# A change to a kernel

A Trainium2 kernel in raw Bass. Each change is traced through the code before it is run; then its result is given, and at the end why.

## The inputs

From the reference program:

~~~python
kernel_name = 'mk_adaln_d2_jaxref_r4_15f364'
~~~

The reference program's inputs, by name, type and shape:

~~~text
L0_attn_x: float32 [2, 1024, 512]
L0_attn_Wk: float32 [64, 512]
L0_attn_Wv: float32 [64, 512]
L0_attn_Wq: float32 [64, 512]
L0_attn_Wa_w: float32 [64, 512]
L0_attn_Wa_b: float32 [64]
L0_attn_lam: float32 [64]
L0_attn_norm_w: float32 [64]
L0_attn_Wo: float32 [512, 64]
L0_ffn_w_gate_up: float32 [4096, 512]
L0_ffn_w_proj: float32 [512, 2048]
L0_c: float32 [2, 512]
L0_wmod: float32 [512, 3072]
L1_attn_time_decay: float32 [512]
L1_attn_time_first: float32 [512]
L1_attn_time_mix_key: float32 [1, 1, 512]
L1_attn_time_mix_value: float32 [1, 1, 512]
L1_attn_time_mix_receptance: float32 [1, 1, 512]
L1_attn_Wk: float32 [512, 512]
L1_attn_Wv: float32 [512, 512]
L1_attn_Wr: float32 [512, 512]
L1_attn_Wo: float32 [512, 512]
L1_ffn_wq_gate: int32 [1408, 512]
L1_ffn_s_gate: float32 [1408]
L1_ffn_wq_up: int32 [1408, 512]
L1_ffn_s_up: float32 [1408]
L1_ffn_wq_down: int32 [512, 1408]
L1_ffn_s_down: float32 [512]
L1_c: float32 [2, 512]
L1_wmod: float32 [512, 3072]
~~~

## The kernel

This version passes the check below. Parts that the changes do not touch are left out, as marked.

~~~python
from contextlib import ExitStack
import math
import concourse.bass as bass
from concourse import mybir
F32 = mybir.dt.float32
BF16 = mybir.dt.bfloat16
F16 = mybir.dt.float16
I32 = mybir.dt.int32
ALU = mybir.AluOpType
ACT = mybir.ActivationFunctionType
AX = mybir.AxisListType
P = 128
B, S, D = 2, 1024, 512
KD = D // P
NS = 64
TG = 512
NJ = TG // P
NG = B * S // TG
GB = S // TG
NT = B * S // P
NC = S // P
# ... lines 22 to 31 left out
HS = 16.0
TOP, TINY = 2.0 ** 14, 1e-18
CODES = KD * 2 * H1 + M1 * D
CODE_PARTS = 32
ORDER = (0, 2, 1, 3)
SHARED = KD * (TG + 1) + 3 * KD * TG + KD * TG + 4 * KD * P + 8 * TG
PAIRS, DOWN_PAIRS = KD * H0 // D, M0 // 2
SECTIONS = [(a, j) for a in range(2) for j in range(6)]
KIND = {0: 0, 1: 1, 3: 2, 4: 3}
GATE_ROWS = [n for n, (_, j) in enumerate(SECTIONS) if j not in KIND]
EARLY_SECTIONS = 5
WSTEPS = 7
# ... lines 44 to 46 left out
class Count:
    def __init__(self, eng, sem, start=0):
        self.eng, self.sem, self.start, self.n = eng, sem, start, 0
    def did(self, ins):
        ins.then_inc(self.sem, 1)
        self.n += 1
    def settle(self):
        self.eng.wait_ge(self.sem, self.start + self.n)
# ... lines 55 to 61 left out
def finish_section(nc, dve, c, keep, n, src, done, mark):
    a, j = SECTIONS[n]
    if j in KIND:
        kind = KIND[j]
        one, scale = (1.0 if kind in (1, 3) else 0.0), (HS if kind >= 2 else 1.0)
# ... lines 67 to 81 left out
    ins = nc.vector.scalar_tensor_tensor(dst, sgn, -1.0, dst, ALU.add, ALU.mult)
    if (a, j) == (1, 5):
        c.link(ins)
        ins = nc.vector.tensor_tensor(dst, dst, keep["sdown"][:].unsqueeze(2).broadcast_to([P, KD, B]), ALU.mult)
    return ins
def head(nc, dram, keep, scan, sems, whole, ctx):
# ... lines 88 to 91 left out
    def sem(name):
        sems[name] = whole.enter_context(nc.semaphore(name))
        return sems[name]
    ident, ones, groupmean, modv, bmax = keep["ident"], keep["ones"], keep["groupmean"], keep["modv"], keep["bmax"]
# ... lines 96 to 119 left out
    lprev, be, kt = upin, z, sq
# ... lines 121 to 138 left out
    py = [pcum[:, 2 * NJ * NS - (B - b) * NS:2 * NJ * NS - (B - b - 1) * NS] for b in range(B)]
# ... lines 140 to 142 left out
    x_in = [sem(f"x_in{i}") for i in range(2)]
# ... lines 144 to 147 left out
        sem(n) for n in ("consts", "act_steps", "c_silu", "lam_sig", "dve_steps"))
    mod_ps, mod_out, row_out, mod_row, mod_kept = (
        sem(n) for n in ("mod_ps", "mod_out", "row_out", "mod_row", "mod_kept"))
    var_ready, rstd_ready, xn_ready = sem("var_ready"), sem("rstd_ready"), sem("xn_ready")
    t_full, h_ready, proj = sem("t_full"), sem("h_ready"), sem("proj")
    z_ready, tanh_z, sq_ready, norm_ready, inorm_ready = (
        sem(n) for n in ("z_ready", "tanh_z", "sq_ready", "norm_ready", "inorm_ready"))
    v_out, kq_ready, la_ready, alpha_ready, cum_ready, lp_ready, exps_ready, tilde_ready, bt_kept = (
        sem(n) for n in ("v_out", "kq_ready", "la_ready", "alpha_ready", "cum_ready", "lp_ready", "exps_ready",
                         "tilde_ready", "bt_kept"))
# ... lines 158 to 188 left out
    def _(sp):
        def load_x(u):
            g = ORDER[u]
            if u >= 2:
                sp.wait_ge(t_full, (u - 2) * KD + KD)
            sp.dma_start(x[:, u % 2], dram["x"][g * TG:(g + 1) * TG, :].rearrange("(j p) d -> p j d", p=P)
                         ).then_inc(x_in[u % 2], 16)
# ... lines 196 to 283 left out
    def _(act):
        def cast(q, i):
# ... lines 286 to 289 left out
            if i < 2:
                kind, dst, scale = ((ACT.Abs, wabs, 2.0), (ACT.Sign, wsgn, 1.0))[i]
# ... lines 292 to 294 left out
        def modulated(u, k):
            b = ORDER[u] // GB
            act.wait_ge(t_full, u * KD + k + 1)
            if k == 0:
                act.wait_ge(mod_out, 2)
                if u:
                    act.wait_ge(proj, u)
            nc.scalar.activation(hT[:, k], pt[k % 2][:], ACT.Identity, scale=modv[:, 1, k, b:b + 1],
                                 bias=modv[:, 0, k, b:b + 1]).then_inc(h_ready, 1)
# ... lines 304 to 422 left out
    def _(pe):
# ... lines 424 to 442 left out
        def feature_major(u, k):
            if k == 0:
                pe.wait_ge(xn_ready, u * NJ + NJ)
            if k >= 2:
                pe.wait_ge(h_ready, u * KD + k - 1)
            elif u and k == 0:
                pe.wait_ge(h_ready, u * KD - 1)
                if u >= 2:
                    pe.wait_ge(kt_out, 2 * NJ)
            elif u:
                pe.wait_ge(h_ready, u * KD)
                if u >= 2:
                    pe.wait_ge(l_out, 2 * NJ)
            for j in range(NJ):
                t = nc.tensor.transpose(pt[k % 2][:, j * P:(j + 1) * P], x[:, u % 2, j, k * P:(k + 1) * P], ident[:])
            t.then_inc(t_full, 1)
# ... lines 459 to 605 left out
    def _(dve):
# ... lines 607 to 618 left out
        def norm_rows(u, j):
            if j == 0:
                dve.wait_ge(rstd_ready, u + 1)
                if u:
                    dve.wait_ge(xn_ready, u * NJ)
                c.link(nc.vector.scalar_tensor_tensor(nmr[:], mv[:, :, 0], -1.0, rstd[:, u % 2], ALU.mult, ALU.mult))
            nc.vector.tensor_scalar(x[:, u % 2, j], x[:, u % 2, j], rstd[:, u % 2, j:j + 1], nmr[:, j:j + 1],
                                    ALU.mult, ALU.add).then_inc(xn_ready, 1)
# ... lines 627 to 665 left out
        def tilted(u, i):
# ... lines 667 to 670 left out
            if i < 2:
                ins = nc.vector.tensor_tensor(kt[u % 2][:, :, i], chunk(scan["kq"], u)[:, :, i], upin[u % 2], ALU.mult)
            elif i == 2:
                if u >= 2:
                    dve.wait_ge(kt_full, (u - 1) * NJ)
                ins = nc.vector.tensor_tensor(qy[u % 2][:], chunk(scan["kq"], u)[:, :, 1], up[u % 2], ALU.mult)
            else:
# ... lines 678 to 680 left out
                ins = nc.vector.tensor_tensor(bt[u % 2][:], chunk(scan["kq"], u)[:, :, 0], be[u % 2], ALU.mult)
# ... lines 682 to 695 left out
        def ternary(q, i):
            if (q, i) != (0, 0):
                dve.wait_ge(w_steps, number[q, i] - 1)
            wt, scale = keep["wt"][:, 2 * q:2 * q + 2], wscale[:, q % 2]
# ... lines 700 to 703 left out
            elif i == 2:
                ins = nc.vector.tensor_tensor(whash[:], scale, wabs[:, q % 2], ALU.is_lt)
            elif i == 3:
                dve.wait_ge(w_cast, 3 * q + 2)
                ins = nc.vector.tensor_tensor(whash[:], whash[:], wsgn[:, q % 2], ALU.mult)
            elif i == 4:
                ins = nc.vector.tensor_tensor(whash[:], whash[:], scale, ALU.mult)
            elif i == 5:
                dve.wait_ge(w_cast, 3 * q + 3)
                ins = nc.vector.tensor_tensor(whash[:], whash[:], wt, ALU.subtract)
            else:
                ins = nc.vector.tensor_tensor(wt, wt, whash[:], ALU.add)
# ... lines 716 to 869 left out
GENERAL = ("started", "rows_ready", "cols_full", "cols_ready", "beta_ready", "h_ready", "read_full", "e_ready", "err_full",
           "gate_ready", "w_ready", "diag_ready", "spread_full", "decay_ready", "y_full", "y_out", "back_full", "back_out")
def general_scan(nc, keep, scan, mem, banks, signals, ctx):
# ... lines 873 to 881 left out
    diag, yT = part(NS, P), part(NS, P)
# ... lines 883 to 885 left out
    at = {signals[n][0]: signals[n][1] for n in GENERAL}
    block = ctx.enter_context(nc.Block())
    @block.vector
    def _(dve):
        with dve.If(dve.value_load(keep["settled"][:]) == 0):
# ... lines 891 to 894 left out
            with dve.Fori(0, NT) as n:
# ... lines 896 to 905 left out
                with dve.Fori(0, P) as t:
# ... lines 907 to 918 left out
                    nc.vector.tensor_scalar(diag[:], keep["ident"][0:NS, :], w[:], None, ALU.mult
                                            ).then_inc(diag_ready, 1)
# ... lines 921 to 925 left out
                    nc.vector.tensor_copy(yT[:, bass.ds(t, 1)], p_y[0:NS, 0:1]).then_inc(y_out, 1)
                dve.wait_ge(back_full, at[back_full] + n + 1)
                nc.vector.tensor_copy(keep["y"][:, bass.ds(n, 1)].rearrange("p o d -> p (o d)"), p_back[:, 0:NS]
                                      ).then_inc(back_out, 1)
            dve.wait_ge(back_out, at[back_out] + NT)
    @block.scalar
    def _(act):
        with act.If(act.value_load(keep["settled"][:]) == 0):
            with act.Fori(0, NT) as n:
                with act.Fori(0, P) as t:
                    act.wait_ge(err_full, at[err_full] + n * P + t + 1)
                    nc.scalar.activation(gate[:], p_err[0:NS, 0:1], ACT.Tanh, scale=0.5 / SURPRISE).then_inc(gate_ready, 1)
    @block.tensor
    def _(pe):
        with pe.If(pe.value_load(keep["settled"][:]) == 0):
            ident, ones = keep["ident"], keep["ones"]
            with pe.Fori(0, NT) as n:
                pe.wait_ge(rows_ready, at[rows_ready] + n + 1)
# ... lines 944 to 946 left out
                with pe.Fori(0, P) as t:
                    s = n * P + t
                    pe.wait_ge(cols_ready, at[cols_ready] + n + 1)
                    pe.wait_ge(h_ready, at[h_ready] + s + n + 1)
                    nc.tensor.matmul(p_read[:, 0:2], h[:], cols[:, 0:2, bass.ds(t, 1)].rearrange("p k o -> p (k o)"),
                                     start=True, stop=True).then_inc(read_full, 1)
                    pe.wait_ge(e_ready, at[e_ready] + s + 1)
                    nc.tensor.matmul(p_err[:, 0:1], e[:, 1:2].broadcast_to([NS, P]), e[:, 1:2],
                                     start=True, stop=True).then_inc(err_full, 1)
                    pe.wait_ge(diag_ready, at[diag_ready] + s + 1)
                    nc.tensor.matmul(p_spread[:, 0:P], ones[0:NS, :], diag[:], start=True, stop=True
                                     ).then_inc(spread_full, 1)
                    pe.wait_ge(h_ready, at[h_ready] + s + n + 2)
                    nc.tensor.matmul(p_y[:, 0:1], h[:], cols[:, 1, bass.ds(t, 1)], start=True, stop=True
                                     ).then_inc(y_full, 1)
                pe.wait_ge(y_out, at[y_out] + (n + 1) * P)
                nc.tensor.matmul(p_back[:, 0:NS], yT[:], ident[0:NS, 0:NS], start=True, stop=True).then_inc(back_full, 1)
def groups(nc, dram, keep, scan, shared, sems, ctx):
# ... lines 965 to 968 left out
    def sem(name):
        return ctx.enter_context(nc.semaphore(name))
    ident, ones, modv, gates, bmax = keep["ident"], keep["ones"], keep["modv"], keep["gates"], keep["bmax"]
    wdecay, first, mix = keep["wdecay"], keep["first"], keep["mix"]
    h16 = [sb(f"h16_{i}", [P, 2, KD, TG], F16) for i in range(2)]
    th, hid, parts16 = sb("th", [P, TG]), sb("hid", [P, 2, TG]), sb("parts16", [P, 3, 2, TG], F16)
    sqh, acc, tmp = sb("sqh", [P, 2, TG]), sb("acc", [P, TG]), sb("tmp", [P, 2, TG])
# ... lines 976 to 982 stand in the diff
    nmr, ysum = sb("g_nmr", [P, NJ]), sb("g_ysum", [P, NJ])
    bnd, fac, wmax1 = sb("bnd", [P, 8]), sb("fac", [P, 8]), sb("wmax1", [P, CODE_PARTS])
    taken_shared = [0]
    def part(*shape):
# ... lines 987 to 991 left out
    hm = part(KD, TG + 1)
    xmix = part(3, KD, TG)
    rw = part(KD, TG)
    w1 = part(4, KD, P)
    kd, vv, ea, eb, fa, fb, den, rt = (part(TG) for _ in range(8))
    run, num = hm[:, 0:3], hm[:, 3, 0:TG]
# ... lines 998 to 1000 left out
    wmod = [xs[2 + i] for i in range(2)]
    CUT = CODES // CODE_PARTS
    flat = xs[3][:].rearrange("p j d -> p (j d)")
# ... lines 1004 to 1012 left out
    pg = [pb(f"g_g{i}", [P, TG]) for i in range(2)]
    pd = [pb(f"g_d{j}", [P, TG]) for j in range(NJ)]
    po = [pb(f"g_o{i}", [P, TG]) for i in range(2)]
    x_in = [sem(f"gx_in{i}") for i in range(NG)]
    w1_in = [sem(f"w1_in{i}") for i in range(4)]
    codes_in, codes_kept = [sem(f"codes_in{i}") for i in range(2)], [sem(f"codes_kept{i}") for i in range(2)]
    codes_out, wi_in, wo_in, out_done = sem("codes_out"), sem("wi_in"), sem("wo_in"), sem("out_done")
    gate_full, up_full, th_ready, gate_free, up_free = (
# ... lines 1021 to 1026 stand in the diff
    h_ready, hl_ready = sem("gh_ready"), sem("hl_ready")
    edge_ready, pre_ready, xm_ready = sem("edge_ready"), sem("pre_ready"), sem("xm_ready")
    v_free, r_free = sem("v_free"), sem("r_free")
    d_ready, relu_ready, e_out, f_out, f_free, run_ready, rw_ready = (
        sem(n) for n in ("d_ready", "relu_ready", "e_out", "f_out", "f_free", "run_ready", "rw_ready"))
# ... lines 1032 to 1037 left out
    ROUNDS, CHUNKS, CASTS, TERNARY = HC * R, HC, 3 * PAIRS, WSTEPS * PAIRS
# ... lines 1039 to 1043 left out
    ATT = [54 + 56 * i for i in range(NG)]
    SUMS = [3 * M0 * (i + 1) + 1 for i in range(NG)]
    SPLIT = M0 + 1
    CODES_FROM, CODES_TILES = SPLIT, 22
    BOUND = 3 * (CODES_FROM + CODES_TILES) + 3
# ... lines 1049 to 1058 stand in the diff
        else:
            n, odd = divmod(q - 1, 2)
            n += len(PREFIX_STEPS)
        return (HC + n // (R + 1), n % (R + 1)) if 0 <= n < STEPS and not odd else None
# ... lines 1063 to 1076 left out
        t -= NG * M0
        return 1, t // M1, t % M1, NG + t // M1
    def first_tile(f):
        return M0 * f if f <= NG else NG * M0 + M1 * (f - NG)
# ... lines 1081 to 1087 stand in the diff
    def wait_full(eng, *key):
        eng.wait_ge(side_full[use[key] % 2], use[key] // 2 + 1)
    def wait_freed(eng, *key):
        eng.wait_ge(side_free[use[key] % 2], use[key] // 2 + 1)
    def bank(*key):
        return po[use[key] % 2]
    def freed(*key):
# ... lines 1095 to 1100 stand in the diff
        def take(*key):
            n = use[key] = len(use)
            if n >= 2:
                pe.wait_ge(side_free[n % 2], n // 2)
            return po[n % 2], side_full[n % 2]
        def feature_major(key, k):
            n = norm_no[key]
            dst, full = take(key, k)
            if k == 0:
                pe.wait_ge(xn_ready, n * NJ + NJ)
            for j in range(NJ):
                t = nc.tensor.transpose(dst[:, j * P:(j + 1) * P], xn[:, j, k * P:(k + 1) * P], ident[:])
# ... lines 1113 to 1119 stand in the diff
        def attention(i, j):
# ... lines 1121 to 1130 stand in the diff
                mm = nc.tensor.matmul(dst[:, i * P:(i + 1) * P], bmax[:, first + i:first + i + 1].broadcast_to([P, P]), ident[:],
                                      start=True, stop=True)
            mm.then_inc(full, 1)
        def scan_unit(n, r):
            w = scan["w"]
            if r < R:
# ... lines 1137 to 1139 left out
                elif n > HC:
                    wait_freed(pe, "h", n - 1)
                for b in range(B):
                    t = b * NC + n
                    for kind in range(2):
# ... lines 1145 to 1148 left out
                        at = (2 * b + kind) * NS
# ... lines 1150 to 1160 left out
            for b in range(B):
                t, at = b * NC + n, b * NS
# ... lines 1163 to 1166 left out
        def settled():
            dst, full = take("ok")
            pe.wait_ge(ok_ready, 2)
            nc.tensor.transpose(dst[0:1, 0:P], okp[:, 3:4], ident[:]).then_inc(full, 1)
# ... lines 1171 to 1190 left out
        def sums(f):
# ... lines 1192 to 1194 left out
            for j in range(NJ):
                for i, rows in enumerate((acc, sqh[:, (M0 - 1) % 2])):
# ... lines 1197 to 1208 left out
        def mixed_out(i, j):
            dst, full = take("o", i, j)
            if j == 0:
                pe.wait_ge(wo_in, i * 16 + 16)
                pe.wait_ge(rw_ready, (i + 1) * KD)
            for k in range(KD):
# ... lines 1215 to 1231 stand in the diff
                    mean(p, d + 3)
        def side(q):
            if scan_step(q):
                scan_unit(*scan_step(q))
# ... lines 1236 to 1241 left out
            if q == SETTLED_AT + 2:
                settled()
            for f in range(1, 2 * NG):
                c = q - PREP[f]
                if f < NG:
                    if c == 4:
                        y_transposes(f)
# ... lines 1249 to 1267 left out
        def projected(t, i):
# ... lines 1269 to 1275 left out
            for s in range(2):
                for k in range(KD):
                    if m == 0 and i == 0:
                        pe.wait_ge(hl_ready if s else h_ready, f * KD + k + 1)
# ... lines 1280 to 1282 left out
        def product(t):
# ... lines 1284 to 1288 left out
            for j in range(NJ):
                if m == 0:
                    pe.wait_ge(pd_free, f * NJ + j + 1)
# ... lines 1292 to 1294 left out
                if done:
                    mm.then_inc(pd_full, 1)
# ... lines 1297 to 1311 left out
    def vector_program(dve, tiles):
        c.eng = adds.eng = dve
        def root_of(key, src, scale, add):
            n = root_no[key] = len(root_no)
            ins = nc.vector.tensor_scalar(var[:, n], src, scale, add, ALU.mult, ALU.add)
            if key[0] == "sums":
                ins.then_inc(freed(*key), 1)
# ... lines 1319 to 1321 left out
        def wait_root(key):
            dve.wait_ge(rstd_ready, root_no[key] + 1)
            return rstd[:, root_no[key]]
        def add_to(x, j):
            adds.did(nc.vector.tensor_tensor(x[:, j], x[:, j], tmp[:, j % 2], ALU.add))
        def norm_stats(i, j):
            adds.settle()
            c.did(nc.vector.bn_stats(stats[:, j], xs[i][:, j]))
        def norm_sums(key):
            c.settle()
            nc.vector.memset(taken[:], 0.0)
            for j in range(NJ):
                c.did(nc.vector.bn_aggr(mv[:, j], stats[:, j]))
            c.settle()
            root_of(key, mv[:, :, 1], 1.0, EPS_LN)
# ... lines 1337 to 1343 stand in the diff
                                        ALU.mult, ALU.add).then_inc(xn_ready, 1)
        def y_squares(i):
            y = keep["y"][:, ORDER[i] * NJ:(ORDER[i] + 1) * NJ]
            if i:
                dve.wait_ge(hl_ready, i * KD)
            c.link(nc.vector.tensor_tensor(ysq, y, y, ALU.mult))
            c.link(nc.vector.tensor_reduce(ysum[:], ysq, AX.X, ALU.add))
            root_of(("yT", i), ysum[:], 1.0 / NS, EPS_RMS0)
        def y_rows(i):
            root = wait_root(("yT", i))
            nc.vector.tensor_tensor(yn, keep["y"][:, ORDER[i] * NJ:(ORDER[i] + 1) * NJ],
                                    root.unsqueeze(2).broadcast_to([P, NJ, NS]), ALU.mult).then_inc(y_ready, 1)
        def attended(i, j, row, *key):
            wait_full(dve, *key)
            if (i, j, row) == (0, 0, 2):
                dve.wait_ge(gates_in, 3 * 16)
            adds.settle()
            nc.vector.tensor_tensor(tmp[:, j % 2], bank(*key)[:], gates[:, row, ORDER[i] // GB], ALU.mult
# ... lines 1362 to 1390 stand in the diff
            if layer:
                ins = nc.vector.tensor_tensor(tmp[:, j % 2], pd[j][:], row, ALU.mult)
            else:
                root = wait_root(("sums", f))
                ins = nc.vector.scalar_tensor_tensor(tmp[:, j % 2], pd[j][:], root[:, j:j + 1], row, ALU.mult, ALU.mult)
            ins.then_inc(pd_free, 1)
        def residual(f, half):
            for j in (2 * half, 2 * half + 1):
                gated(f, j)
            for j in (2 * half, 2 * half + 1):
                dve.wait_ge(pd_free, (f + 1) * NJ + j + 1)
                add_to(xs[f % NG], j)
                block_no[f, j] = adds.n
            add_no[f] = adds.n
        def scan_evac(n, r):
            wait_full(dve, "res", n, r)
            src = bank("res", n, r)[:, 0:2 * B * NS].rearrange("p (b k d) -> p b k d", b=B, k=2)
            if r == 0:
                ins = nc.vector.tensor_tensor(scan["base"], scan_v[:, :, n:n + 1].broadcast_to([P, B, 2, NS]), src, ALU.subtract)
            else:
                ins = nc.vector.tensor_tensor(scan["res"], scan["base"], src, ALU.subtract)
            ins.then_inc(freed("res", n, r), 1)
        def weighted(n, r):
# ... lines 1414 to 1421 left out
            for b in range(B):
                ins = nc.vector.scalar_tensor_tensor(scan["w"][:, b, s % 2], src[:, b, 0], sur[:, b:b + 1], src[:, b, 0],
                                                     ALU.mult, ALU.add)
            ins.then_inc(w_ready, 1)
        def states(n):
# ... lines 1427 to 1434 left out
            for b in range(B):
                t = b * NC + n
                ins = nc.vector.scalar_tensor_tensor(scan["state"][:, b, 1 - n % 2], bank("h", n)[0:NS, b * NS:(b + 1) * NS],
                                                     gh[:, t:t + 1], scan["kept"][:, b], ALU.mult, ALU.add)
            ins.then_inc(freed("h", n), 1)
# ... lines 1440 to 1469 left out
        def ternary(p, i):
            wt, at = keep["wt"][:, 2 * (PAIRS + p):2 * (PAIRS + p) + 2], TERNARY + (WSTEPS - 2) * p
# ... lines 1472 to 1478 left out
            if i == 2:
                for half in range(2):
                    wait_freed(dve, "mean", p, half)
                ins = nc.vector.tensor_tensor(whash, wscale, wabs, ALU.is_lt)
            elif i == 3:
                dve.wait_ge(w_cast, CASTS + 3 * p + 2)
                ins = nc.vector.tensor_tensor(whash, whash, wsgn, ALU.mult)
            elif i == 4:
                ins = nc.vector.tensor_tensor(whash, whash, wscale, ALU.mult)
            elif i == 5:
                dve.wait_ge(w_cast, CASTS + 3 * p + 3)
                ins = nc.vector.tensor_tensor(whash, whash, wt, ALU.subtract)
            else:
                ins = nc.vector.tensor_tensor(wt, wt, whash, ALU.add)
# ... lines 1493 to 1569 left out
        def maxima(i, m):
# ... lines 1571 to 1578 left out
            nc.vector.tensor_tensor(kd[:], kd[:], run[:, 0, 0:TG], ALU.subtract).then_inc(d_ready, 1)
# ... lines 1580 to 1585 left out
        def denominators(i, m):
            b = ORDER[i] // GB
            c.link(nc.vector.tensor_tensor_scan(run[:, 2, 1:TG + 1], ea[:], eb[:], state[:, b, 2, m:m + 1], ALU.mult, ALU.add))
            nc.vector.tensor_copy(state[:, b, :, m:m + 1], run[:, :, TG:TG + 1]).then_inc(run_ready, 1)
        def outputs(i, m, step):
            n = i * KD + m
            if step == 0:
                dve.wait_ge(f_out, n + 1)
                c.did(nc.vector.tensor_tensor(num, fa[:], run[:, 1, 0:TG], ALU.mult))
                c.did(nc.vector.tensor_tensor(vv[:], fb[:], vv[:], ALU.mult))
            elif step == 1:
                c.did(nc.vector.tensor_tensor(den[:], fa[:], run[:, 2, 0:TG], ALU.mult))
                c.settle()
                nc.vector.tensor_tensor(num, num, vv[:], ALU.add).then_inc(v_free, 1)
                nc.vector.tensor_tensor(den[:], den[:], fb[:], ALU.add).then_inc(f_free, 1)
            elif step < 4:
                dve.wait_ge(f_free, n + 1)
                part = den[:, (step - 2) * TG // 2:(step - 1) * TG // 2]
                c.did(nc.vector.reciprocal(part, part))
            else:
# ... lines 1606 to 1608 left out
                c.settle()
                dve.wait_ge(r_free, n + 1)
                if i and m == 0:
                    wait_full(dve, "o", i - 1, NJ - 1)
# ... lines 1613 to 1634 stand in the diff
                first_bounds()
        def side(q):
            for f in range(1, NG):
                j = q - PREP[f] - 7
# ... lines 1639 to 1648 left out
            if q in (SETTLED_AT, SETTLED_AT + 2):
                settled((q - SETTLED_AT) // 2)
# ... lines 1651 to 1732 left out
    def scalar_program(act, tiles):
        def y_columns(i):
            wait_full(act, "yT", i)
            nc.scalar.activation(ynT, bank("yT", i)[0:NS, :], ACT.Copy, scale=keep["normw"][:]).then_inc(freed("yT", i), 1)
        def modulated(f, k):
            key, (layer, i) = ("x", f), divmod(f, NG)
            b, n = ORDER[i] // GB, f * KD + k
# ... lines 1740 to 1751 stand in the diff
            if i and k == 0:
                act.wait_ge(rw_ready, i * KD)
            nc.scalar.activation(hm[:, k, 1:TG + 1], bank(key, k)[:], ACT.Identity, scale=modv[:, 5, k, b:b + 1],
                                 bias=modv[:, 4, k, b:b + 1]).then_inc(freed(key, k), 1)
        def earlier(i, w, k):
# ... lines 1757 to 1762 left out
            nc.scalar.activation(xmix[:, w, k], hm[:, k, 0:TG], ACT.Copy, scale=omix[:, w, k:k + 1]).then_inc(pre_ready, 1)
        def code(p):
# ... lines 1765 to 1768 left out
            nc.scalar.activation(codes16[:, p % 2], codes[:, p % 2], ACT.Copy, bias=-128.0).then_inc(codes_out, 1)
        def surprise(n, r):
# ... lines 1771 to 1776 left out
            nc.scalar.activation(sur, err, ACT.Tanh, scale=0.5 / SURPRISE).then_inc(gated_ready, 1)
        def kept_state(n):
            if n > HC:
                wait_freed(act, "h", n - 1)
            for b in range(B):
                ins = nc.scalar.activation(scan["kept"][:, b], scan["state"][:, b, n % 2], ACT.Copy,
                                           scale=g1[:, b * NC + n:b * NC + n + 1])
            ins.then_inc(kept_ready, 1)
        def outputs(n):
# ... lines 1786 to 1793 left out
            nc.scalar.activation(keep["y"][:].rearrange("p (b n) d -> p b n d", b=B)[:, :, n],
                                 bank("y", n)[:, 0:B * NS].rearrange("p (b d) -> p b d", b=B), ACT.Copy).then_inc(freed("y", n), 1)
# ... lines 1796 to 1804 left out
        def section_row(n):
            wait_full(act, "row", n)
            nc.scalar.activation(wmod[(n - EARLY_SECTIONS) % 2][0:B, 0], bank("row", n)[0:B, :], ACT.Copy
                                 ).then_inc(freed("row", n), 1)
        def cast(p, i):
# ... lines 1810 to 1813 left out
            dst, kind, scale = ((wabs, ACT.Abs, 2.0), (wsgn, ACT.Sign, 1.0),
                                (keep["wt"][:, 2 * (PAIRS + p):2 * (PAIRS + p) + 2], ACT.Copy, 1.0))[i]
            nc.scalar.activation(dst, wraw[:, p % 2], kind, scale=scale).then_inc(w_cast, 1)
# ... lines 1817 to 1820 left out
        def gate_tanh(t):
            layer, _, m, _ = place(t)
            act.wait_ge(gate_full, t + 1)
            scale = keep["sgate1"][:, m:m + 1] if layer else 0.5 / HS
            nc.scalar.activation(th[:], pg[0][:], ACT.Tanh, scale=scale).then_inc(th_ready, 1)
        def high_part(t):
# ... lines 1827 to 1830 left out
            nc.scalar.activation(parts16[:, t % 3, 0], hid[:, t % 2], ACT.Copy).then_inc(hi_ready, 1)
            if layer == 0:
# ... lines 1833 to 1836 left out
                nc.scalar.activation(sqh[:, m % 2], hid[:, t % 2], ACT.Square).then_inc(sq_ready, 1)
        def evacuated(i, m, w):
# ... lines 1839 to 1841 left out
            if w < 2:
                nc.scalar.activation((kd, vv)[w][:], bank(*key)[:], ACT.Copy).then_inc(freed(*key), 1)
            else:
                nc.scalar.activation(rt[:], bank(*key)[:], ACT.Tanh, scale=0.5).then_inc(freed(*key), 1)
        def slacks(i, m):
# ... lines 1847 to 1849 left out
            nc.scalar.activation(eb[:], kd[:], ACT.Relu, scale=-1.0, bias=wdecay[:, m:m + 1]).then_inc(relu_ready, 1)
            nc.scalar.activation(ea[:], kd[:], ACT.Relu, bias=ndecay[:, m:m + 1]).then_inc(relu_ready, 1)
            nc.scalar.activation(fa[:], kd[:], ACT.Relu, bias=first[:, m:m + 1]).then_inc(relu_ready, 1)
            nc.scalar.activation(fb[:], kd[:], ACT.Relu, scale=-1.0, bias=nfirst[:, m:m + 1]).then_inc(relu_ready, 1)
        def exponentials(i, m):
            act.wait_ge(relu_ready, (i * KD + m + 1) * 4)
            nc.scalar.activation(eb[:], eb[:], ACT.Exp, scale=-1.0)
            nc.scalar.activation(ea[:], ea[:], ACT.Exp, scale=-1.0).then_inc(e_out, 1)
# ... lines 1858 to 1869 stand in the diff
            n, stage = section_part(q)
            if EARLY_SECTIONS <= n < len(SECTIONS) and stage == 0:
                section_row(n)
            down_casts(q)
            for f in range(1, 2 * NG):
                s = q - PREP[f]
                if f < NG:
                    if s == 4:
                        y_columns(f)
                    s -= 10
                if 6 <= s < 6 + KD:
                    modulated(f, s - 6)
# ... lines 1882 to 1906 left out
    def pool_program(pool, tiles):
        def root(*key):
# ... lines 1909 to 1911 left out
            if key[0] == "sums":
                wait_freed(pool, *key)
            else:
                pool.wait_ge(var_ready, var_no[key])
# ... lines 1916 to 1922 stand in the diff
            _, _, m, f = place(t)
            pool.wait_ge(sq_ready, t + 1)
            if m == 1:
                if f:
                    wait_full(pool, "sums", f - 1)
                nc.gpsimd.tensor_tensor(acc[:], sqh[:, 0], sqh[:, 1], ALU.add).then_inc(acc_ready, 1)
            else:
                pool.wait_ge(acc_ready, f * ADDS + m - 1)
                nc.gpsimd.tensor_tensor(acc[:], acc[:], sqh[:, m % 2], ALU.add).then_inc(acc_ready, 1)
        def side(q):
            for f in range(1, 2 * NG):
                s = q - PREP[f]
                if f < NG:
                    if s == 0:
                        root("yT", f)
                    if s == 11:
                        root("x", f)
# ... lines 1940 to 1944 left out
            if q in SUMS:
                root("sums", SUMS.index(q))
            for i in range(NG):
                if q == ATT[i] - 1:
                    root("y", i)
        if tiles.start == 0:
            nc.gpsimd.memset(power[:], -0.5).then_inc(pool_steps, 1)
            pool.wait_ge(pool_steps, 1)
            root("yT", 0)
            root("x", 0)
# ... lines 1955 to 1959 left out
            if t < NG * M0 and 1 <= t % M0 < M0 - 1:
                squares(t)
            side(3 * t + 2)
    def sync_program(sp, tiles):
# ... lines 1964 to 1969 stand in the diff
            sp.dma_start(dram["out"][g * TG + j * P:g * TG + (j + 1) * P, :], xs[i][:, j]).then_inc(out_done, 16)
        def store_x(i):
            g = ORDER[i]
            sp.wait_ge(added, add_no[NG + i])
            sp.dma_start(dram["out"][g * TG:(g + 1) * TG, :].rearrange("(j p) d -> p j d", p=P), xs[i][:]
                         ).then_inc(out_done, 16)
        def load_w1(n):
# ... lines 1977 to 1979 left out
            sp.dma_start(w1[:, n % 4], dram["w1"][m][:, w]).then_inc(w1_in[n % 4], 16)
        def load_wo(i):
            wait_full(sp, "kvr", i, KD - 1, 0)
            sp.dma_start(wo, dram["wo1"].rearrange("(k p) n -> p k n", p=P)).then_inc(wo_in, 16)
        def load_codes(p):
            if p >= 2:
                sp.wait_ge(codes_out, p - 1)
            sp.dma_start(codes[:, p % 2], dram["codes"][:, p * CUT:(p + 1) * CUT]).then_inc(codes_in[p % 2], 16)
        def store_codes(p):
            sp.wait_ge(codes_out, p + 1)
            sp.dma_start(dram["codes16"][:, p * CUT:(p + 1) * CUT], codes16[:, p % 2]).then_inc(codes_kept[p % 2], 16)
# ... lines 1991 to 1996 left out
        def load_down():
            wait_product(sp, M0 * (NG - 1) + M1 - 1)
            sp.dma_start(wdown1[:, 0:M1], dram["codes16"][:, KD * 2 * H1:].rearrange("p (m n) -> p m n", n=D)).then_inc(wi_in, 16)
        def load_raw(p):
# ... lines 2001 to 2003 left out
            sp.dma_start(wraw[:, p % 2], dram["wt"][2 * q:2 * q + 2].rearrange("o p n -> p o n")).then_inc(wraw_in[p % 2], 16)
        def load_wmod(n):
# ... lines 2006 to 2008 left out
            sp.dma_start(wmod[i % 2][:], dram[f"wmod{a}"][:, j * D:(j + 1) * D].rearrange("(k p) n -> p k n", p=P)
                         ).then_inc(wmod_in[i % 2], 16)
        def gate_row(n):
            i = GATE_ROWS.index(n)
            sp.wait_ge(row_out, i + 1)
            for b in range(B):
                sp.dma_start(dram["rows"][i, b].rearrange("(f p) -> p f", p=P), keep["gcol"][:, i % 2, b * KD:(b + 1) * KD],
                             allow_slow_non_contiguous=True).then_inc(row_kept, 16)
            sp.wait_ge(row_kept, 16 * B * (i + 1))
            sp.dma_start(gates[:, i], dram["rows"][i].rearrange("b n -> (b n)").partition_broadcast(P)).then_inc(gates_in, 16)
        def side(q):
# ... lines 2020 to 2022 left out
            n, stage = section_part(q)
            if EARLY_SECTIONS <= n < len(SECTIONS):
                if stage == 1 and n + 2 < len(SECTIONS):
                    load_wmod(n + 2)
# ... lines 2027 to 2037 stand in the diff
            load_codes(1)
            load_x(2)
            for n in range(4):
                load_w1(n)
        for t in tiles:
# ... lines 2043 to 2050 left out
            if t == CODES_FROM + CODES_TILES:
# ... lines 2052 to 2054 left out
                load_x(3)
# ... lines 2056 to 2107 left out
def build(nc, dram):
    with ExitStack() as whole:
        def sb(name, shape, dt=F32):
            return whole.enter_context(nc.sbuf_tensor(name, shape, dt))
        keep = {
            "ident": sb("ident", [P, P]), "ones": sb("ones", [P, P]), "groupmean": sb("groupmean", [P, P], BF16),
            "normw": sb("normw", [NS, 1]), "wo0": sb("wo0", [NS, D]), "csilu": sb("csilu", [P, 2, KD, B]),
            "sgate1": sb("sgate1", [P, M1]), "sgu1": sb("sgu1", [P, M1]), "wdecay": sb("wdecay", [P, KD]),
            "first": sb("first", [P, KD]), "mix": sb("mix", [P, 3, KD]), "modv": sb("modv", [P, 8, KD, B]),
            "sdown": sb("sdown", [P, KD]), "gcol": sb("gcol", [P, 4, KD * B]), "okay": sb("okay", [P, NT + 8]),
            "gates": sb("gates", [P, 4, B, D]), "y": sb("y", [P, NT, NS]), "settled": sb("settled", [1, 1], I32),
# ... lines 2119 to 2146 left out
        dram["rows"] = nc.dram_tensor("gate_rows", (len(GATE_ROWS), B, D), F32).ap()
        dram["codes16"] = nc.dram_tensor("codes_f16", (P, CODES), F16).ap()
# ... lines 2149 to 2151 left out
        with ExitStack() as ctx:
            mem = ctx.enter_context(nc.sbuf_tensor("gs_mem", [P, 1536], F32))
            banks = [ctx.enter_context(nc.psum_tensor(f"gs_p{i}", [P, TG], F32)) for i in range(6)]
            signals = {n: (whole.enter_context(nc.semaphore(f"gs_{n}")), 0) for n in GENERAL}
# ... lines 2156 to 2158 left out
def kernel(**inputs):
# ... lines 2160 to 2188 left out
    dram, fed = {}, {}
    for name in _INS:
        v = _np.ascontiguousarray(arrays[name])
        fed[f"in_{name}"] = v
        dram[name] = nc.dram_tensor(f"in_{name}", v.shape, _mybir.dt.from_np(v.dtype), kind="ExternalInput").ap()
    dram["out"] = nc.dram_tensor("out_0", (B * S, D), F32, kind="ExternalOutput").ap()
# ... lines 2195 to 2197 left out
~~~

## The check

Each version is built for the chip and then run in the instruction-level simulator with its race detector on. The run must end, and the outputs must be finite and agree with the reference within bounds. A version can fail by a data race, a semaphore race, a deadlock, NaN or inf, wrong values, a read of memory that it has not written, or a refusal by the build. The simulator fills memory that was never written with NaN and refuses most reads of bytes that still belong to an earlier tile.

## Change 1, to the kernel above

~~~diff
--- before.py
+++ after.py
@@ -976,7 +976,7 @@
     xs = [sb(f"x{i}", [P, NJ, D]) for i in range(NG)]
     xn, hf = sb("xn", [P, NJ, D]), sb("hf", [P, 2, TG])
     ysq, yn = (hf[:, 0, i * NJ * NS:(i + 1) * NJ * NS].rearrange("p (j d) -> p j d", d=NS) for i in range(2))
-    ynT = hf[0:NS, 1]
+    ynT, wo_gated = hf[0:NS, 1], sqh[0:NS, 0]
     stats, mv, taken = sb("g_stats", [P, NJ, 6]), sb("g_mv", [P, NJ, 2]), sb("g_taken", [P, 1])
     ROOTS = 4 * NG + NG
     var, rstd, power = sb("g_var", [P, ROOTS, NJ]), sb("g_rstd", [P, ROOTS, NJ]), sb("g_power", [P, NJ])
@@ -1021,6 +1021,7 @@
         sem(n) for n in ("gate_full", "up_full", "th_ready", "gate_free", "up_free"))
     hi_ready, lo_ready, sq_ready, acc_ready = sem("hi_ready"), sem("lo_ready"), sem("gsq_ready"), sem("acc_ready")
     d_done, pd_full, pd_free, added = sem("d_done"), sem("pd_full"), sem("pd_free"), sem("added")
+    wo_ready, yT_full, yT_out = sem("first_wo_ready"), sem("first_yT_full"), sem("first_yT_out")
     side_full, side_free = [sem(f"side_full{i}") for i in range(2)], [sem(f"side_free{i}") for i in range(2)]
     steps, pool_steps, w1_max = sem("g_steps"), sem("pool_steps"), sem("w1_max")
     var_ready, rstd_ready, y_ready, xn_ready = sem("gvar_ready"), sem("grstd_ready"), sem("yn_ready"), sem("g_xn_ready")
@@ -1049,10 +1050,10 @@
     PERIOD, FIRST = 9, 11
     MIXES = (((0, 0),), ((0, 1),), ((0, 2), (1, 0)), ((0, 3), (1, 1), (2, 0)), ((1, 2), (1, 3), (2, 1)), ((2, 2), (2, 3)))
     mix_no = {m: n for n, m in enumerate(sum(MIXES, ()))}
-    PREFIX, PREFIX_STEPS = 7, (-6, -5, -4)
+    PREFIX, PREFIX_STEPS = 7, (-4, -2)
     STEPS = HC * (R + 1)
     SECTION, SECTION_PERIOD = 3, 6
-    SETTLED_AT = 43
+    SETTLED_AT = 45
     def scan_step(q):
         if q < 0:
             n, odd = (PREFIX_STEPS.index(q) if q in PREFIX_STEPS else STEPS), 0
@@ -1081,7 +1082,7 @@
     def wait_product(eng, t):
         layer, i, m, f = place(t)
         if m == MT[layer] - 1:
-            eng.wait_ge(pd_full, (f + 2) * NJ)
+            eng.wait_ge(pd_full, (f + 1 + FILLED) * NJ)
         else:
             eng.wait_ge(d_done, t + 1 - f)
     use = {}
@@ -1095,6 +1096,7 @@
         return side_free[use[key] % 2]
     root_no, var_no, add_no, block_no, code_no, roots = {}, {}, {}, {}, {}, []
     c, adds = Count(None, steps), Count(None, added)
+    FILLED = 2
     norms = sorted([(PREP[f] or 0, ("x", f)) for f in range(2 * NG)] + [(ATT[i], ("y", i)) for i in range(NG)])
     norm_no = {key: n for n, (_, key) in enumerate(norms)}
     def tensor_program(pe, tiles):
@@ -1113,7 +1115,7 @@
             t.then_inc(full, 1)
         def y_transposes(i):
             dst, full = take("yT", i)
-            pe.wait_ge(y_ready, i + 1)
+            pe.wait_ge(y_ready, i)
             for j in range(NJ):
                 t = nc.tensor.transpose(dst[0:NS, j * P:(j + 1) * P], yn[:, j], ident[:])
             t.then_inc(full, 1)
@@ -1121,10 +1123,20 @@
             dst, full = take("a", i, j)
             wait_freed(pe, "yT", i)
             nc.tensor.matmul(dst[:], ynT[:, j * P:(j + 1) * P], keep["wo0"][:], start=True, stop=True).then_inc(full, 1)
+        def first_columns(j):
+            y = keep["y"][:, ORDER[0] * NJ + j]
+            nc.tensor.transpose((pg + po)[j][0:NS, 0:P], y, ident[:]).then_inc(yT_full, 1)
         def first_attention(j):
             if j == 0:
-                wait_freed(pe, "yT", 0)
-            nc.tensor.matmul(pd[j][:], ynT[:, j * P:(j + 1) * P], keep["wo0"][:], start=True, stop=True).then_inc(pd_full, 1)
+                pe.wait_ge(wo_ready, 1)
+            pe.wait_ge(yT_out, j + 1)
+            nc.tensor.matmul(pd[j][:], ynT[:, j * P:(j + 1) * P], wo_gated, start=True, stop=True).then_inc(pd_full, 1)
+        def first_major(k):
+            if k == 0:
+                pe.wait_ge(xn_ready, NJ)
+            for j in range(NJ):
+                t = nc.tensor.transpose(pd[k][:, j * P:(j + 1) * P], xn[:, j, k * P:(k + 1) * P], ident[:])
+            t.then_inc(pd_full, 1)
         def spread_bounds(which, first, n):
             dst, full = take("bound", which)
             for i in range(n):
@@ -1215,17 +1227,18 @@
                 mm = nc.tensor.matmul(dst[:], rw[:, k, j * P:(j + 1) * P], wo[:, k, :], start=(k == 0), stop=(k == KD - 1))
             mm.then_inc(full, 1)
         def prefix(q):
-            if q == -5:
+            if q == -7:
+                for j in range(NJ):
+                    first_columns(j)
+            if q == -6:
                 for j in range(NJ):
                     first_attention(j)
             if q == -3:
                 for k in range(KD):
-                    feature_major(("x", 0), k)
+                    first_major(k)
             if scan_step(q):
                 scan_unit(*scan_step(q))
-            if q == -6:
-                y_transposes(0)
-            if q == -5:
+            if q == -4:
                 spread_bounds(0, 0, 3)
             for p, d in down_pairs(q):
                 if d in (-3, -2):
@@ -1337,7 +1350,9 @@
         def norm_rows(key):
             root, n, x = wait_root(key), norm_no[key], xs[key[1] % NG]
             c.link(nc.vector.scalar_tensor_tensor(nmr[:], mv[:, :, 0], -1.0, root, ALU.mult, ALU.mult))
-            if n:
+            if n == 1:
+                dve.wait_ge(pd_full, FILLED * NJ)
+            elif n:
                 wait_full(dve, norms[n - 1][1], KD - 1)
             for j in range(NJ):
                 nc.vector.tensor_scalar(xn[:, j], x[:, j], root[:, j:j + 1], nmr[:, j:j + 1],
@@ -1362,29 +1377,29 @@
                                     ).then_inc(freed(*key), 1)
             wait_freed(dve, *key)
             add_to(xs[i], j)
+        def first_weights():
+            nc.vector.scalar_tensor_tensor(wo_gated, keep["wo0"][:], keep["normw"][:], gates[0:NS, 0, ORDER[0] // GB],
+                                           ALU.mult, ALU.mult).then_inc(wo_ready, 1)
         def first_attention(j):
-            if j == 0:
-                dve.wait_ge(x_in[0], 16)
+            root = wait_root(("yT", 0))
+            dve.wait_ge(x_in[j], 16)
             dve.wait_ge(pd_full, j + 1)
-            adds.settle()
-            nc.vector.tensor_tensor(tmp[:, j % 2], pd[j][:], gates[:, 0, ORDER[0] // GB], ALU.mult).then_inc(pd_free, 1)
-            dve.wait_ge(pd_free, j + 1)
-            add_to(xs[0], j)
+            adds.did(nc.vector.scalar_tensor_tensor(xs[0][:, j], pd[j][:], root[:, j:j + 1], xs[0][:, j], ALU.mult, ALU.add))
         def first_rows(k):
             b = ORDER[0] // GB
             dve.wait_ge(h_ready, k + 1)
             if k >= 2:
                 dve.wait_ge(hl_ready, k - 1)
-            nc.vector.tensor_scalar(hf[:, k % 2], bank(("x", 0), k)[:], modv[:, 3, k, b:b + 1], modv[:, 2, k, b:b + 1],
-                                    ALU.mult, ALU.add).then_inc(freed(("x", 0), k), 1)
+            nc.vector.tensor_scalar(hf[:, k % 2], pd[k][:], modv[:, 3, k, b:b + 1], modv[:, 2, k, b:b + 1],
+                                    ALU.mult, ALU.add).then_inc(pd_free, 1)
         def attention(i, j):
             if j == 0:
-                dve.wait_ge(x_in[i], 16)
+                dve.wait_ge(x_in[i], 2 * 16)
             attended(i, j, 0, "a", i, j)
         def gated(f, j):
             layer, i = f // NG, f % NG
             row = gates[:, 3 if layer else 1, ORDER[i] // GB]
-            dve.wait_ge(pd_full, (f + 1) * NJ + j + 1)
+            dve.wait_ge(pd_full, (f + FILLED) * NJ + j + 1)
             adds.settle()
             if f == 0 and j == 0:
                 dve.wait_ge(gates_in, 2 * 16)
@@ -1613,22 +1628,20 @@
                 nc.vector.tensor_tensor(rw[:, m], num, den[:], ALU.mult).then_inc(rw_ready, 1)
         def prefix(q):
             if q == -7:
+                first_weights()
                 y_squares(0)
             if q == -5:
                 for j in range(NJ):
                     first_attention(j)
                     norm_stats(0, j)
                 norm_sums(("x", 0))
-            if q == -4:
-                norm_rows(("x", 0))
             if q == -3:
                 for k in range(KD):
                     first_rows(k)
             scan_first(q)
-            if q == -6:
-                y_rows(0)
-            if q == -5:
+            if q == -4:
                 first_maxima()
+                norm_rows(("x", 0))
             down_steps(q)
             scan_second(q)
             if q == -2:
@@ -1740,12 +1753,18 @@
             wait_full(act, key, k)
             if k == 0 and f >= 2:
                 act.wait_ge(up_full, first_tile(f - 1))
-            if f:
-                act.wait_ge(hl_ready, n - 1)
+            act.wait_ge(hl_ready, n - 1)
             sc, bi = modv[:, layer * 4 + 3, k, b:b + 1], modv[:, layer * 4 + 2, k, b:b + 1]
             nc.scalar.activation(h16[f % 2][:, 0, k], bank(key, k)[:], ACT.Identity, scale=sc, bias=bi).then_inc(h_ready, 1)
-            if f:
-                nc.scalar.activation(hf[:, k % 2], bank(key, k)[:], ACT.Identity, scale=sc, bias=bi).then_inc(freed(key, k), 1)
+            nc.scalar.activation(hf[:, k % 2], bank(key, k)[:], ACT.Identity, scale=sc, bias=bi).then_inc(freed(key, k), 1)
+        def first_columns(j):
+            act.wait_ge(yT_full, j + 1)
+            nc.scalar.activation(ynT[:, j * P:(j + 1) * P], (pg + po)[j][0:NS, 0:P], ACT.Copy).then_inc(yT_out, 1)
+        def first_modulated(k):
+            b = ORDER[0] // GB
+            act.wait_ge(pd_full, NJ + k + 1)
+            nc.scalar.activation(h16[0][:, 0, k], pd[k][:], ACT.Identity, scale=modv[:, 3, k, b:b + 1],
+                                 bias=modv[:, 2, k, b:b + 1]).then_inc(h_ready, 1)
         def modulated1(i, k):
             key, b = ("y", i), ORDER[i] // GB
             wait_full(act, key, k)
@@ -1858,12 +1877,13 @@
             nc.scalar.activation(fa[:], fa[:], ACT.Exp, scale=-1.0)
             nc.scalar.activation(fb[:], fb[:], ACT.Exp, scale=-1.0).then_inc(f_out, 1)
         def prefix(q):
+            if q == -7:
+                for j in range(NJ):
+                    first_columns(j)
             scan_part(q)
-            if q == -6:
-                y_columns(0)
             if q == -3:
                 for k in range(KD):
-                    modulated(0, k)
+                    first_modulated(k)
             down_casts(q)
         def side(q):
             scan_part(q)
@@ -1916,7 +1936,10 @@
             nc.gpsimd.tensor_tensor(rstd[:, n], var[:, n], power[:], ALU.pow).then_inc(rstd_ready, 1)
         def parts(f, k):
             pool.wait_ge(h_ready, f * KD + k + 1)
-            wait_freed(pool, ("x", f), k)
+            if f:
+                wait_freed(pool, ("x", f), k)
+            else:
+                pool.wait_ge(pd_free, k + 1)
             nc.gpsimd.tensor_tensor(h16[f % 2][:, 1, k], hf[:, k % 2], h16[f % 2][:, 0, k], ALU.subtract
                                     ).then_inc(hl_ready, 1)
         def squares(t):
@@ -1964,6 +1987,9 @@
         def load_x(i):
             g = ORDER[i]
             sp.dma_start(xs[i][:], dram["x"][g * TG:(g + 1) * TG, :].rearrange("(j p) d -> p j d", p=P)).then_inc(x_in[i], 16)
+        def load_first(j):
+            at = ORDER[0] * TG + j * P
+            sp.dma_start(xs[0][:, j], dram["x"][at:at + P, :]).then_inc(x_in[j], 16)
         def store_block(i, j):
             g = ORDER[i]
             sp.wait_ge(added, block_no[NG + i, j])
@@ -2027,11 +2053,13 @@
                 if stage == 2 and n in GATE_ROWS:
                     gate_row(n)
         if tiles.start == 0:
-            load_x(0)
+            for j in range(NJ):
+                load_first(j)
             load_raw(0)
             load_raw(1)
             load_wmod(EARLY_SECTIONS)
             load_wmod(EARLY_SECTIONS + 1)
+            sp.wait_ge(x_in[1], 16)
             load_x(1)
         else:
             load_codes(0)
~~~

### Trace

1. Hunks, in order.
 - `wo_gated = sqh[0:NS, 0]`, a [64, 512] F32 view.
 - New semaphores `wo_ready`, `yT_full`, `yT_out`.
 - `PREFIX_STEPS` goes from three entries to `(-4, -2)`; `SETTLED_AT` 43 to 45.
 - `wait_product` and `gated` count `pd_full` with `FILLED = 2`.
 - `y_transposes` waits `y_ready >= i`.
 - PE: `first_columns` (banks `pg+po`), `first_attention` from `wo_gated`, `first_major` into `pd`.
 - PE prefix order changes; `norm_rows` waits `pd_full` for n == 1.
 - DVE: `first_weights`, fused `first_attention`, `first_rows` from `pd`; `attention` waits 32; `norm_rows(("x", 0))` moves after `first_maxima`.
 - ACT: `first_columns`, `first_modulated`; `modulated` loses its f == 0 branches.
 - Pool `parts(0, k)` waits `pd_free`.
 - SP: four `load_first` DMAs, then a wait before `load_x(1)`.

2. Arithmetic of the new first attention. The old form normalised rows of y by root, scaled the transposed rows by `normw`, multiplied by `wo0`, then by the gate. The new form multiplies raw y^T by `wo0 * normw * gate` and scales the result row by `root[:, j:j+1]`. Root belongs to a token (output partition), `normw` to the contraction partition, and the gate to the output column. `gates[0:NS, 0, 0]` comes from `partition_broadcast`-style rows, identical on every partition, so 64 of them serve. The factorisation is exact up to rounding.

3. Operand legality. `first_weights` has three SBUF operands starting at partition 0, with a [64,1] scalar `keep["normw"]`. The fused DVE op has one tensor from PSUM, `pd[j]`, and one from SBUF, `xs[0][:, j]`, with an SBUF pointer scalar. The Trainium skill's PSUM page permits at most one PSUM tensor input, which holds. The output equals in1 element for element. `wo_gated` is 64 x 512 and the matmul output is [128, 512] fp32, one bank.

4. Does the transposed y in `po[0]`, `po[1]` meet later side traffic? `take` for n = 0 and 1 has no wait. `first_columns` writes pg0, pg1, po0, po1. At q = -6 PE waits `yT_out` up to 4, so ACT has read all four banks. The first printed takes are `scan_unit` and `spread_bounds` at q = -4, after that. A `mean` take at q = -7 would come sooner; `down_pairs` is left out, so nothing printed shows one. From q = -6 on the wait covers it.

5. `sqh[:, 0]` as `wo_gated`. DVE writes it and PE waits `wo_ready >= 1`. The next writer is ACT's Square at m = 0. ACT has by then passed `first_modulated`, waiting `pd_full >= NJ + k + 1 = 5`, and PE matmuls complete in order, so the four reads are over.

6. `pd` banks. Attention raises `pd_full` to 1..4. DVE reads `pd[j]` after j+1; `norm_stats` does `adds.settle()`, so all reads have completed before `norm_sums` and `norm_rows`. `first_major(0)` waits `xn_ready >= 4`, which follows them. It raises `pd_full` to 5..8. ACT reads `pd[k]` at 5+k; DVE `first_rows(k)` waits `h_ready >= k+1`, so the two readers of one bank are ordered. DVE increments `pd_free` to 1..4. `product` for f = 0, m = 0 waits `pd_free >= j+1`: PE writes only after both reads.

7. Later counts. Group f = 0 ends at `pd_full` 12: `wait_product` asks (0+1+2)*4 = 12, and `gated(0, j)` asks 8+j+1. The last block f = 7 asks 9*4+4 = 40, and 8+8*4 = 40. `pd_free` still has four increments before `gated`; `residual` asks (f+1)*4+j+1. Both agree.

8. `hf` reuse. `first_rows(0)` overwrites `ysq` in `hf[:, 0]`, whose reduce was linked earlier. `first_rows(1)` overwrites `ynT` in `hf[:, 1]`; DVE already waited `pd_full >= 4`, after PE's last `ynT` read. `parts(0, k)` waits `h_ready` k+1 and `pd_free` k+1, the latter incremented by the `hf` write itself. `first_rows(k >= 2)` waits `hl_ready >= k-1`, the Pool read of the same half.

9. Removed waits. `y_rows(0)` is gone, so `y_rows(1)` makes `y_ready` 1, and `y_transposes(1)` asks 1. Keys `("yT", 0)` and `("x", 0)` leave `use`; `norm_rows` with n == 1 would have looked up `("x", 0)`, and now waits `pd_full >= 8`, after the last `first_major` read of `xn`. The `tmp` and `pd_free` waits of the old first attention have no remaining object.

10. x loads. `x_in[j]` gets 16 from `load_first(j)`. SP waits `x_in[1] >= 16` before `load_x(1)` adds 16 more, so can DVE's `x_in[1] >= 16` be met by the wrong DMA? No: the second begins only once the first has given its full 16. `x_in[2]` and `x_in[3]` receive their second load in the later tile program. `attention(i)` for i = 1..3 asks 32, which matches. Rows `ORDER[0]*TG + j*P` match the `(j p)` layout.

11. Deadlock in the prefix. At q = -7 DVE issues `first_weights` first and PE and ACT need only constants and y. PE q = -6 needs `wo_ready` and `yT_out`. DVE q = -5 needs `rstd_ready` 1: Pool computes `root("yT", 0)` first, from `y_squares(0)` at q = -7. At q = -4 PE runs the scan unit and bounds before waiting on `xn_ready` at q = -3, while DVE does `scan_first` and `first_maxima` before `norm_rows`. PE has already issued what those need. ACT `scan_part` bodies are left out; the old step at -4 also preceded the q = -3 stage.

12. Scan shift. For q > 0, n = (q-1)/2 + 2 instead of + 3, so the last unit moves 2 later, and `SETTLED_AT` moves by 2. q = 0 gives an odd remainder and None. Whether `PREP[2]` leaves room is left out, as is R.

13. `gates` row 0 is read by `first_weights` without a wait; the old `first_attention` read the same row at q = -5, also without one, and who loads row 0 is left out. `gated(0, 0)` counts 2*16 for row 1, so row 0 is the first load, made before `EARLY_SECTIONS`, that is in the earlier head block. The read is in a later block.

14. Weighing. No printed line gives a fault. The riskiest new access is the reuse of `pd` for transposes, closed by `pe.wait_ge(xn_ready, NJ)` and `pe.wait_ge(pd_free, f * NJ + j + 1)`. What remains is unseen: an early `mean` take and the two-step-later scan end. The forecast is a pass.

Verdict before the run: it passes the check (chance of passing: 82 in 100).

### Result

The version passed the check. It also gave the right result on a Trainium2 chip.

## Why change 1 passed

A near version failed with a semaphore race:

~~~text
SemaphoreRace: DVE (I-3427) waits for semaphore $196 gx_in1 >= 16, which can be met by SP (I-4442) (incremented it to 16) and also by SP (I-4449) (incremented it to 32): on hardware the wait may pass after either.
~~~

From that version to this one:

~~~diff
--- before.py
+++ after.py
@@ -1116,5 +1116,5 @@
         def y_transposes(i):
             dst, full = take("yT", i)
-            pe.wait_ge(y_ready, i + 1)
+            pe.wait_ge(y_ready, i)
             for j in range(NJ):
                 t = nc.tensor.transpose(dst[0:NS, j * P:(j + 1) * P], yn[:, j], ident[:])
@@ -2060,4 +2060,5 @@
             load_wmod(EARLY_SECTIONS)
             load_wmod(EARLY_SECTIONS + 1)
+            sp.wait_ge(x_in[1], 16)
             load_x(1)
         else:
~~~

The easiest place to break is `x_in[1]`, which now counts two loads: `load_first(1)` into `xs[0][:, 1]`, then `load_x(1)` into `xs[1]`. DVE's `dve.wait_ge(x_in[j], 16)` at j = 1 must mean the first. `sp.wait_ge(x_in[1], 16)` before `load_x(1)` keeps it so: the second DMA is issued only after the first has given its full 16, and `attention(1)` asks `2 * 16`.

The near version lacks that line. Its message names `gx_in1 >= 16` on DVE, met by SP at 16 and also at 32; the pair is likely `load_first(1)` and `load_x(1)`. The rule comes from the message, and the Trainium skill's DMA page gives the chip side: two DMAs in flight on one semaphore can fill the count before the first has landed. Harm from that on a chip: not run.

The near version also kept `pe.wait_ge(y_ready, i + 1)`. With `y_rows(0)` gone, `y_rows(1)` brings `y_ready` to 1, while `y_transposes(1)` would ask 2; that hang is not run, since the race was reported. The passing version asks `i`.

The refilled `pd` banks hold too: `first_major` waits `xn_ready` 4, and `product` waits `pd_free`, which follows both readers.

The trace in hindsight. The forecast was right. Step 10 decided it, by asking whether `x_in[1] >= 16` could be met by the wrong DMA and closing that with the SP wait; step 9 closed the other line that the near version had wrong, with `y_ready` 1 for `y_transposes(1)`. The counts recompute: 12 for f = 0 and 40 for f = 7 on `pd_full`. Steps 4, 11, 12 and 13 rested partly on left-out lines: an early `mean` take, the scan bodies, `PREP` and R, and who loads gate row 0. The pass settles these doubts for the simulator, and the right result on the chip agrees with it.

To carry over. When a change makes one DMA semaphore serve a second load, check that the second load is issued only after the first load's full 16, or only after each wait that counts the first load alone, and that later waits ask 32. When the first producer on a counter is removed, lower each remaining wait on it by that producer's count.
